# A change to a kernel

A Trainium2 kernel in raw Bass. Each change is traced through the code before it is run; then its result is given, and at the end why.

## The inputs

From the reference program:

~~~python
kernel_name = 'mk_gnn_resnorm_d1_gnn_r8_6ab0a4'
_drawn_inputs = setup_inputs
def setup_inputs(seed: int=0):
    np.random.seed(seed)
    _w = jnp.asarray
    def _rec_inputs():
        import jax
        import jax.numpy as jnp
        _gk = jax.random.key(seed)
        x = -0.0005121 + 1.001 * jax.random.normal(jax.random.fold_in(_gk, 1), (6250, 64), jnp.float32)
        src = jax.random.randint(jax.random.fold_in(_gk, 2), (200000,), 0, 6250, jnp.int32)
        dst = jax.random.randint(jax.random.fold_in(_gk, 3), (200000,), 0, 6250, jnp.int32)
        _o = jnp.argsort(dst, stable=True)
        src = src[_o]
        dst = dst[_o]
        return (x, src, dst)
    x, src, dst = _rec_inputs()
    def _L0_gnn_setup():
        import jax, jax.numpy as jnp
        import numpy as np
        N_NODES = 6250
        N_EDGES = 100000
        IN_CH = 64
        HID = 128
        OUT_CH = 64
        BN_EPS = 1e-05
        key = jax.random.key(seed)
        k = jax.random.split(key, 6)
        x = jax.random.normal(k[0], (N_NODES, IN_CH), dtype=jnp.float32)
        edge_index = jax.random.randint(k[1], (2, N_EDGES), 0, N_NODES, dtype=jnp.int64)
        gamma = jnp.ones((IN_CH,), dtype=jnp.float32)
        beta = jnp.zeros((IN_CH,), dtype=jnp.float32)
        W1 = jax.random.normal(k[2], (2 * IN_CH, HID), dtype=jnp.float32) * 0.05
        b1 = jnp.zeros((HID,), dtype=jnp.float32)
        W2 = jax.random.normal(k[3], (HID, OUT_CH), dtype=jnp.float32) * 0.05
        b2 = jnp.zeros((OUT_CH,), dtype=jnp.float32)
        return {'x': x, 'edge_index': edge_index, 'gamma': gamma, 'beta': beta, 'W1': W1, 'b1': b1, 'W2': W2, 'b2': b2}
    _L0_gnn_all = _L0_gnn_setup()
    _L0_gnn_in = {k: v for k, v in _L0_gnn_all.items() if k in ('gamma', 'beta', 'W1', 'b1', 'W2', 'b2')}
    del _L0_gnn_all
    return {'x': x, 'src': src, 'dst': dst, 'L0_gnn_gamma': _L0_gnn_in['gamma'], 'L0_gnn_beta': _L0_gnn_in['beta'], 'L0_gnn_W1': _L0_gnn_in['W1'], 'L0_gnn_b1': _L0_gnn_in['b1'], 'L0_gnn_W2': _L0_gnn_in['W2'], 'L0_gnn_b2': _L0_gnn_in['b2']}
def setup_inputs(seed=0):
    import zlib
    import numpy as np
    out = dict(_drawn_inputs(seed))
    spreads = {'L0_gnn_gamma': (1.0, 0.2),
     'L0_gnn_beta': (0.0, 0.504),
     'L0_gnn_b1': (0.0, 0.1),
     'L0_gnn_b2': (0.0, 0.1)}
    factors = {}
    for name, (base, spread) in spreads.items():
        noise = np.random.default_rng([zlib.crc32(name.encode()), seed]).standard_normal(out[name].shape)
        drawn = base * np.exp(spread * noise) if base else spread * noise
        out[name] = jnp.asarray(drawn.astype(out[name].dtype))
    for name, factor in factors.items():
        out[name] = (out[name] * factor).astype(out[name].dtype)
    return out
~~~

## The kernel

This version passes the check below. Parts that the changes do not touch are left out, as marked.

~~~python
import concourse.bass as bass
import concourse.mybir as mybir
import numpy as np
from contextlib import ExitStack
def edge_conv_program(nc, x, src, dst, gamma, beta, W1, b1, W2, b2, out):
    f32, i32, bf16 = mybir.dt.float32, mybir.dt.int32, mybir.dt.bfloat16
    ALU, ACT, AX = mybir.AluOpType, mybir.ActivationFunctionType, mybir.AxisListType
    P = 128
    N, C = x.shape
    E = src.shape[0]
    HID = W1.shape[1]
    TG = 4
    GE = TG * P
    SG = 7
    SE = SG * GE
    NSB = -(-E // (2 * SE)) * 2
    ITERS, IG = NSB // 2, 2 * SG
    EP = NSB * SE
    EC = EP // P
    TILES = EP // P
    GT = -(-E // P)
    TB = -(-TILES // P)
    FULL_T = E // P
    REST = E - FULL_T * P
    TA = (N - (P - 1)) // P
    NA = P * TA
    TL = -(-(N - NA) // P)
    PL = (N - NA) // TL
    NB = TA + TL
    NP = NB * P
    XR = N // 16 * 16
    ELAST = E - (P - 1) * EC
    WIDE = 112
    SCALE = -(2.0 ** 112)
    EPS = 1e-5
    CREDIT_ST, CREDIT_DMA = 2, 16
    ENDS_AT = [SG + 1, 2 * SG + 1]
    ENDS_SEEN = 2 * SG - 2
    assert PL * TL == N - NA and 0 < ELAST <= EC and TB * P >= TILES
    x_pad = nc.dram_tensor("x_pad", [NP + P, C], f32, kind="Internal").ap()
    keys_dram = nc.dram_tensor("keys_dram", [EP + 1], f32, kind="Internal").ap()
    run_dram = nc.dram_tensor("run_dram", [EP, C], f32, kind="Internal").ap()
    dst_dram = nc.dram_tensor("dst_dram", [EP], i32, kind="Internal").ap()
    ends_dram = nc.dram_tensor("ends_dram", [NP + P + 1], i32, kind="Internal").ap()
    ctx = ExitStack()
    with ctx:
        def sb(name, shape, dt=f32):
            return ctx.enter_context(nc.sbuf_tensor(name, shape, dt))
        def pb(name, shape, dt=f32):
            return ctx.enter_context(nc.psum_tensor(name, shape, dt))
        def sem(name):
            return ctx.enter_context(nc.semaphore(name))
        ident = sb("ident", [P, P])
        tri = sb("tri", [P, P])
        ones = sb("ones", [P, P])
        slot_col = sb("slot_col", [P, 1])
        sb_base = sb("sb_base", [P, NSB])
        zeros = sb("zeros", [P, C])
        zeros_i = sb("zeros_i", [P, NB + 1], i32)
        front_key = sb("front_key", [1, 1])
        src_t = sb("src_t", [P, TB, P], i32)
        src_f = sb("src_f", [P, TB, P])
        src_ix = sb("src_ix", [P, TB * P], i32)
        dst_r = sb("dst_r", [P, EC + 1], i32)
        keys = sb("keys", [P, EC])
        step = sb("step", [P, EC])
        win0 = sb("win0", [P, NSB + 1], i32)
        win_step = sb("win_step", [P, NSB])
        win_key = sb("win_key", [P, NSB])
        order_col = sb("order_col", [P, 4])
        order_min = sb("order_min", [1, 1])
        in_order = sb("in_order", [1, 1], i32)
        xn = sb("xn", [P, NB, C])
        xc = sb("xc", [P, NB, C])
# ... lines 75 to 86 left out
        bn = sb("bn", [P, 6])
        ix = [sb(f"ix{u}", [P, SG * TG], i32) for u in range(2)]
        xs = sb("xs", [P, IG, TG, C])
        kb2 = sb("kb2", [P, 2 * (SE + 1)])
        kb = [kb2[:, u * (SE + 1):(u + 1) * (SE + 1)] for u in range(2)]
        xwin = [sb(f"xwin{u}", [P, C]) for u in range(2)]
        xw = [sb(f"xw{u}", [P, 3, C], bf16) for u in range(2)]
        xw_rest = sb("xw_rest", [P, C])
        onehot = sb("onehot", [P, 2, GE], bf16)
        cnt = sb("cnt", [P, 2, SG])
        cnt_sb = sb("cnt_sb", [P, 2])
        cum_i = sb("cum_i", [P, 2], i32)
        reset = sb("reset", [C, SG, GE])
        feat = sb("feat", [P, 2, GE])
        hid = sb("hid", [HID, 2, GE])
        runmax = sb("runmax", [C, 2, GE])
        rows = [sb(f"rows{u}", [P, SG, TG * C]) for u in range(2)]
        assert NP <= 2 * (SE + 1)
        best = kb2[0:C, 0:NP]
        pair_ix = sb("pair_ix", [P, 2], i32)
        pair = sb("pair", [P, 2, C])
        dst_row = sb("dst_row", [1, P], i32)
# ... lines 109 to 119 left out
        ps_msg = pb("ps_msg", [P, 2, GE])
        ps_rows = pb("ps_rows", [P, 2, GE])
        CUM = slice(TG * C, TG * C + 1)
        assert TG * C + 1 <= GE
        ps_src = [ps_feat[:, 0, 0:P], ps_feat[:, 1, 0:P], ps_hid[:, 0, 0:P], ps_hid[:, 1, 0:P]]
        ps_order = ps_msg[0:1, 0, 0:P]
        ps_sum = ps_msg[:, 1, 0:C]
        ps_var = ps_rows[:, 0, 0:2]
        ps_bias = ps_rows[:, 1, 0:1]
        consts_ready = sem("consts_ready")
        zero_ready = sem("zero_ready")
        src_pad_ready, pads_ready = sem("src_pad_ready"), sem("pads_ready")
        src_in, src_pad_in = sem("src_in"), sem("src_pad_in")
        dst_in, x_in, win_in, par_in = sem("dst_in"), sem("x_in"), sem("win_in"), sem("par_in")
        xpad_out, keys_out, ends_zeroed = sem("xpad_out"), sem("keys_out"), sem("ends_zeroed")
        src_f_ready, src_ps, src_ix_ready = sem("src_f_ready"), sem("src_ps"), sem("src_ix_ready")
        keys_ready = sem("keys_ready")
        g_dst_out, g_dst_in, g_ix, g_pair_in = sem("g_dst_out"), sem("g_dst_in"), sem("g_ix"), sem("g_pair_in")
        g_feat_ps, g_feat, g_hid_ps, g_hid = sem("g_feat_ps"), sem("g_feat"), sem("g_hid_ps"), sem("g_hid")
        g_msg_ps, g_msg, g_merged = sem("g_msg_ps"), sem("g_msg"), sem("g_merged")
        g_rows_ps, g_rows, g_own, g_out = sem("g_rows_ps"), sem("g_rows"), sem("g_own"), sem("g_out")
        g_zero, g_zeroed = sem("g_zero"), sem("g_zeroed")
        order_ready, order_ps, flag_ready = sem("order_ready"), sem("order_ps"), sem("flag_ready")
# ... lines 143 to 145 left out
        wkey_ready = sem("wkey_ready")
        dve_step = sem("dve_step")
        ix_copied = sem("ix_copied")
        rows_in = [sem(f"rows_in{k}") for k in range(IG)]
        key_in = [sem(f"key_in{u}") for u in range(2)]
        xwin_in = [sem(f"xwin_in{u}") for u in range(2)]
        split_step = sem("split_step")
        onehot_ready, reset_ready = sem("onehot_ready"), sem("reset_ready")
# ... lines 154 to 156 left out
        rows_ps, rows_sb = sem("rows_ps"), sem("rows_sb")
        run_out = [sem(f"run_out{u}") for u in range(2)]
        cnt_ready, cum_ps, cum_ready, ends_out = sem("cnt_ready"), sem("cum_ps"), sem("cum_ready"), sem("ends_out")
        cuts = [0, TA // 4, TA // 2, TA * 3 // 4, TA, NB]
        CHUNKS = list(zip(cuts[:-1], cuts[1:]))
        NCH = len(CHUNKS)
        early_in, late_in, last_ready = sem("early_in"), sem("late_in"), sem("last_ready")
# ... lines 164 to 166 left out
        block = ctx.enter_context(nc.Block())
        def early(ap):
            return ap[0:NA].rearrange("(p t) c -> p t c", t=TA) if len(ap.shape) == 2 else ap[0:NA].rearrange("(p t) -> p t", t=TA)
        def late(ap, parts):
            of = ap[NA:NA + parts * TL]
            return of.rearrange("(p t) c -> p t c", t=TL) if len(ap.shape) == 2 else of.rearrange("(p t) -> p t", t=TL)
        def overlapped(ap, start, rows_, width, stride):
            return bass.AP(tensor=ap.tensor, offset=start, ap=[[stride, rows_], [1, width]])
        @block.sync
        def _(sp):
            nfull = FULL_T // P
            sp.dma_start(src_t[:, 0:nfull, :], src[0:nfull * P * P].rearrange("(b t i) -> t b i", t=P, i=P)).then_inc(src_in, 16)
            sp.wait_ge(src_pad_ready, 1)
            left = FULL_T - nfull * P
            sp.dma_start(src_t[0:left, nfull, :],
                         src[nfull * P * P:FULL_T * P].rearrange("(t i) -> t i", i=P)).then_inc(src_pad_in, 16)
            if REST:
                sp.dma_start(src_t[left:left + 1, nfull, 0:REST],
                             src[FULL_T * P:E].rearrange("(t i) -> t i", t=1)).then_inc(src_pad_in, 16)
            sp.wait_ge(pads_ready, 1)
            sp.dma_start(dst_r[0:WIDE, :], overlapped(dst, 0, WIDE, EC + 1, EC)).then_inc(dst_in, 16)
            sp.dma_start(dst_r[WIDE:P - 1, :], overlapped(dst, WIDE * EC, P - 1 - WIDE, EC + 1, EC)).then_inc(dst_in, 16)
            sp.dma_start(dst_r[P - 1:P, 0:ELAST], dst[(P - 1) * EC:E].rearrange("(p t) -> p t", p=1)).then_inc(dst_in, 16)
            sp.wait_ge(pads_ready, 3)
            sp.dma_start(xn[:, 0:TA, :], early(x)).then_inc(x_in, 16)
            sp.dma_start(xn[0:PL, TA:NB, :], late(x, PL)).then_inc(x_in, 16)
            sp.dma_start(x_pad[0:XR, :].rearrange("(a b) c -> a (b c)", a=16),
                         x[0:XR, :].rearrange("(a b) c -> a (b c)", a=16)).then_inc(xpad_out, 16)
            if XR < N:
                sp.dma_start(x_pad[XR:N, :], x[XR:N, :]).then_inc(xpad_out, 16)
            sp.wait_ge(zero_ready, 3)
            for n in range(N, NP + P, P):
                sp.dma_start(x_pad[n:min(n + P, NP + P), :], zeros[0:min(P, NP + P - n), :]).then_inc(xpad_out, 16)
            sp.dma_start(ends_dram[0:NP + P].rearrange("(p t) -> p t", p=P), zeros_i[:, 0:NB + 1]).then_inc(ends_zeroed, 16)
            sp.dma_start(ends_dram[NP + P:NP + P + 1].rearrange("(p t) -> p t", p=1), zeros_i[0:1, 0:1]).then_inc(ends_zeroed, 16)
            sp.dma_start(keys_dram[0:1].rearrange("(p t) -> p t", p=1), front_key[:, :]).then_inc(keys_out, 16)
            sp.wait_ge(keys_ready, 1)
            sp.dma_start(keys_dram[1:EP + 1].rearrange("(p t) -> p t", t=EC), keys[:, :]).then_inc(keys_out, 16)
            sp.wait_ge(keys_out, 32)
            sp.wait_ge(xpad_out, 16 * (1 + (XR < N) + -(-(NP + P - N) // P)))
            sp.wait_ge(flag_ready, 1)
            windowed = sp.value_load(in_order[0:1, 0:1], min_val=0, max_val=1)
            def load_early_ends():
                sp.dma_start(end_n[:, 0:TA], early(ends_dram[1:NP + 1])).then_inc(early_in, 16)
                sp.dma_start(end_p[:, 0:TA], early(ends_dram[0:NP])).then_inc(early_in, 16)
            def load_late_ends():
                sp.dma_start(end_n[:, TA:NB], late(ends_dram[1:NP + 1], P)).then_inc(late_in, 16)
                sp.dma_start(end_p[:, TA:NB], late(ends_dram[0:NP], P)).then_inc(late_in, 16)
            with sp.If(windowed == 1):
              with sp.Fori(0, ITERS) as it:
                  for u in range(2):
                      sp.wait_ge(reset_ready, it * IG + SG * (u + 1))
                      sp.dma_start(kb[u], keys_dram[bass.ds((it * 2 + u) * SE, SE + 1)].rearrange("(a e) -> a e", a=1)
                                   .to_broadcast([P, SE + 1])).then_inc(key_in[u], 16)
                      sp.wait_ge(split_step, it * 8 + 4 * (u + 1))
                      first = sp.value_load(win0[0:1, bass.ds(it * 2 + u, 1)], min_val=0, max_val=N)
                      sp.dma_start(xwin[u][:, :], x_pad[bass.ds(first, P), :]).then_inc(xwin_in[u], 16)
              sp.wait_ge(rows_sb, CREDIT_ST + (ITERS - 1) * IG + ENDS_SEEN - 3)
              load_early_ends()
              sp.wait_ge(ends_out, CREDIT_DMA + 32 * ITERS)
              load_late_ends()
            with sp.Else():
                sp.dma_start(dst_dram.rearrange("(p t) -> p t", t=EC), dst_r[:, 0:EC]).then_inc(g_dst_out, 16)
                sp.wait_ge(g_zero, 1)
                with sp.Fori(0, NSB) as s:
                    sp.dma_start(run_dram[bass.ds(s * SE, SE), :].rearrange("(g p t) c -> p g (t c)", p=P, t=TG),
                                 rows[0][:, :, :]).then_inc(g_zeroed, 16)
                sp.wait_ge(g_zeroed, 16 * NSB)
                sp.wait_ge(g_rows, NB)
                sp.wait_ge(g_own, 2)
                sp.dma_start(early(run_dram), agg[:, 0:TA, :]).then_inc(g_out, 16)
                sp.dma_start(late(run_dram, P), agg[:, TA:NB, :]).then_inc(g_out, 16)
                sp.dma_start(early(ends_dram[1:NP + 1]), own_end[:, 0:TA]).then_inc(g_out, 16)
                sp.dma_start(late(ends_dram[1:NP + 1], P), own_end[:, TA:NB]).then_inc(g_out, 16)
                sp.wait_ge(g_out, 64)
                load_early_ends()
# ... lines 243 to 251 left out
        def _(pool):
# ... lines 253 to 264 left out
            def gather(it):
                for u in range(2):
                    groups = it * IG + SG * (u + 1)
                    if not isinstance(groups, int):
                        groups = pool.to_reg(groups)
                    pool.wait_ge(src_ix_ready, TB)
                    pool.wait_ge(feat_ps, groups)
                    pool.wait_ge(ix_copied, groups)
                    for g in range(SG):
                        for t in range(TG):
                            col = g * TG + t
                            pool.indirect_dma_start(xs[:, u * SG + g, t, :], None, x[:, :],
                                                    bass.IndirectOffsetOnAxis(ap=ix[u][:, col:col + 1], axis=0))\
                                .then_inc(rows_in[u * SG + g], 16)
            def last_edges(t0, t1):
                pool.tensor_scalar(last_ix[:, t0:t1], end_n[:, t0:t1], -1.0, 0.0, ALU.add, ALU.max).then_inc(last_ready, 1)
            def gather_nodes(c):
                stored = run_dram[0:(NSB - 1) * SE if CHUNKS[c][1] <= TA else EP, :]
                for t in range(*CHUNKS[c]):
                    pool.indirect_dma_start(agg[:, t, :], None, stored,
                                            bass.IndirectOffsetOnAxis(ap=last_ix[:, t:t + 1], axis=0)).then_inc(agg_in[c], 16)
# ... lines 286 to 323 left out
        def _(act):
            def copy_ix(it, u):
                act.activation(ix[u][:, :], src_ix[:, bass.ds((it * 2 + u) * SG * TG, SG * TG)], ACT.Copy).then_inc(ix_copied, SG)
            act.wait_ge(pads_ready, 2)
            act.dma_start(win0[:, 1:NSB], bass.AP(tensor=dst.tensor, offset=SE, ap=[[0, P], [SE, NSB - 1], [1, 1]]),
                          allow_slow_non_contiguous=True).then_inc(win_in, 16)
            for h in range(2):
                act.dma_start(w_raw[h * C:(h + 1) * C, :], W1[C:2 * C, :]).then_inc(par_in, 16)
# ... lines 332 to 335 left out
            act.dma_start(b1c[:, :], b1.rearrange("(c a) -> c a", a=1)).then_inc(par_in, 16)
            act.dma_start(b2b[:, :], b2.rearrange("(a c) -> a c", a=1).to_broadcast([P, C])).then_inc(par_in, 16)
            act.sem_inc(rows_sb, CREDIT_ST)
            act.sem_inc(ends_out, CREDIT_DMA)
            for u in range(2):
                act.sem_inc(run_out[u], CREDIT_DMA)
            act.wait_ge(src_ix_ready, TB)
            for u in range(2):
                copy_ix(0, u)
            act.wait_ge(xc_ready, 1)
            act.activation(xc[:, :, :], xc[:, :, :], ACT.Square).then_inc(sq_ready, 1)
            act.wait_ge(std_in, 1)
            act.activation(bn[:, 2:3], bn[:, 1:2], ACT.Sqrt).then_inc(std_ready, 1)
            act.wait_ge(weights_ready, 1)
            act.wait_ge(ends_zeroed, 32)
            act.wait_ge(flag_ready, 1)
            windowed = act.value_load(in_order[0:1, 0:1], min_val=0, max_val=1)
            with act.If(windowed == 1):
                with act.Fori(0, ITERS) as it:
# ... lines 355 to 409 left out
        def _(dve):
            done = [0]
            def chain(ins):
                done[0] += 1
                ins.then_inc(dve_step, 1)
                dve.wait_ge(dve_step, done[0])
            dve.memset(dst_r[:, :], N).then_inc(pads_ready, 1)
            dve.memset(win0[:, :], N).then_inc(pads_ready, 1)
            dve.memset(xn[:, TA:NB, :], 0.0).then_inc(pads_ready, 1)
            dve.memset(zeros[:, :], 0.0).then_inc(zero_ready, 1)
            dve.memset(zeros_i[:, :], 0).then_inc(zero_ready, 1)
            dve.memset(front_key[:, :], -SCALE).then_inc(zero_ready, 1)
            dve.memset(runmax[:, 1, GE - 1:GE], SCALE)
            dve.memset(ones[:, :], 1.0).then_inc(zero_ready, 1)
            dve.sem_inc(reset_ready, IG)
            dve.sem_inc(split_step, 8)
            dve.sem_inc(g_merged, 1)
            dve.wait_ge(src_in, 16)
            dve.wait_ge(src_pad_in, 32 if REST else 16)
            dve.tensor_copy(src_f[:, :, :], src_t[:, :, :]).then_inc(src_f_ready, 1)
            for b in range(TB):
                dve.wait_ge(src_ps, b + 1)
                dve.tensor_copy(src_ix[:, b * P:(b + 1) * P], ps_src[b % 4]).then_inc(src_ix_ready, 1)
            dve.wait_ge(dst_in, 48)
            dve.tensor_scalar(keys[:, :], dst_r[:, 0:EC], SCALE, None, ALU.mult).then_inc(keys_ready, 1)
            chain(dve.tensor_tensor(step[:, :], dst_r[:, 1:EC + 1], dst_r[:, 0:EC], ALU.subtract))
            dve.wait_ge(win_in, 16)
            chain(dve.memset(win0[:, 0:1], 0))
            chain(dve.tensor_tensor(win_step[:, :], win0[:, 1:NSB + 1], win0[:, 0:NSB], ALU.subtract))
            chain(dve.tensor_reduce(order_col[:, 0:1], step[:, :], AX.X, ALU.min))
            chain(dve.tensor_reduce(order_col[:, 1:2], win_step[:, :], AX.X, ALU.max))
            chain(dve.tensor_scalar(order_col[:, 2:3], order_col[:, 1:2], -1.0, float(P - 1), ALU.mult, ALU.add))
            dve.tensor_tensor(order_col[:, 3:4], order_col[:, 0:1], order_col[:, 2:3], ALU.min).then_inc(order_ready, 1)
            dve.wait_ge(consts_ready, 6)
            dve.tensor_scalar(win_key[:, :], win0[:, 0:NSB], slot_col[:, :], SCALE, ALU.add, ALU.mult).then_inc(wkey_ready, 1)
            dve.wait_ge(order_ps, 1)
            chain(dve.tensor_reduce(order_min[:, :], ps_order, AX.X, ALU.min))
            dve.tensor_scalar(in_order[:, :], order_min[:, :], 0.0, None, ALU.is_ge).then_inc(flag_ready, 1)
            dve.wait_ge(x_in, 32)
            dve.tensor_reduce(part[:, 0, :], xn[:, 0:TA, :].rearrange("p t c -> p c t"), AX.X, ALU.add).then_inc(part_ready, 1)
            dve.tensor_reduce(part[:, 1, :], xn[:, TA:NB, :].rearrange("p t c -> p c t"), AX.X, ALU.add).then_inc(part_ready, 1)
            dve.wait_ge(sum_ps, 1)
            chain(dve.tensor_scalar(mean_b[:, :], ps_sum, 1.0 / N, None, ALU.mult))
            dve.tensor_tensor(xc[:, :, :], xn[:, :, :], mean_b[:, :].rearrange("p (a c) -> p a c", a=1).to_broadcast([P, NB, C]),
                              ALU.subtract).then_inc(xc_ready, 1)
            dve.wait_ge(sq_ready, 1)
            dve.tensor_reduce(part_sq[:, 0, :], xc[:, 0:TA, :].rearrange("p t c -> p c t"), AX.X, ALU.add).then_inc(part_ready, 1)
            dve.tensor_reduce(part_sq[:, 1, :], xc[:, TA:NB, :].rearrange("p t c -> p c t"), AX.X, ALU.add).then_inc(part_ready, 1)
            dve.wait_ge(var_ps, 1)
            dve.tensor_scalar(bn[:, 1:2], ps_var[:, 0:1], 1.0 / N, EPS, ALU.mult, ALU.add).then_inc(std_in, 1)
# ... lines 460 to 468 left out
            dve.wait_ge(bias_ps, 1)
            dve.tensor_tensor(bias1[:, :], ps_bias, b1c[:, :], ALU.add).then_inc(weights_ready, 1)
            dve.wait_ge(wkey_ready, 1)
            dve.wait_ge(flag_ready, 1)
            windowed = dve.value_load(in_order[0:1, 0:1], min_val=0, max_val=1)
            with dve.If(windowed == 1):
                with dve.Fori(0, ITERS) as it:
                    base = it * IG
                    for k in range(IG + 3):
                        if k < IG:
                            u, g = divmod(k, SG)
                            e0 = 1 + g * GE
                            if g == 0:
                                n0 = 8 + u * 4
                                dve.wait_ge(xwin_in[u], it * 16 + 16)
                                dve.tensor_copy(xw[u][:, 0, :], xwin[u][:, :]).then_inc(split_step, 1)
                                dve.wait_ge(split_step, it * 8 + (n0 + 1))
                                dve.tensor_tensor(xw_rest[:, :], xwin[u][:, :], xw[u][:, 0, :], ALU.subtract).then_inc(split_step, 1)
                                dve.wait_ge(split_step, it * 8 + (n0 + 2))
                                dve.tensor_copy(xw[u][:, 1, :], xw_rest[:, :]).then_inc(split_step, 1)
                                dve.wait_ge(split_step, it * 8 + (n0 + 3))
                                dve.tensor_tensor(xw[u][:, 2, :], xw_rest[:, :], xw[u][:, 1, :], ALU.subtract).then_inc(split_step, 1)
                                dve.wait_ge(key_in[u], it * 16 + 16)
                            if k >= 2:
                                dve.wait_ge(feat_ps, base + (IG + k - 1))
                            dve.tensor_scalar(onehot[:, k % 2, :], kb[u][:, e0:e0 + GE], win_key[:, bass.ds(it * 2 + u, 1)],
                                              0.0, ALU.is_equal, ALU.add, accum_out=cnt[:, u, g:g + 1]).then_inc(onehot_ready, 1)
                            dve.tensor_tensor(reset[:, g, :], kb[u][0:C, e0:e0 + GE], kb[u][0:C, e0 - 1:e0 - 1 + GE],
                                              ALU.subtract).then_inc(reset_ready, 1)
                            if g == SG - 1:
                                dve.wait_ge(onehot_ready, base + (k + 1))
                                dve.tensor_reduce(cnt_sb[:, u:u + 1], cnt[:, u, :], AX.X, ALU.add).then_inc(cnt_ready, 1)
                        if k in ENDS_AT:
                            u = ENDS_AT.index(k)
# ... lines 503 to 507 left out
                        if 0 <= j < IG:
# ... lines 509 to 514 left out
                            dve.tensor_tensor_scan(runmax[:, j % 2, :], reset[:, j % SG, :], ps_msg[0:C, j % 2, :],
                                                   runmax[:, (j + 1) % 2, GE - 1:GE], ALU.add, ALU.max).then_inc(run_ready, 1)
            with dve.Else():
                dve.memset(rows[0][:, :, :], 0.0).then_inc(g_zero, 1)
                dve.memset(best, SCALE).then_inc(g_msg, 1)
                with dve.Fori(0, GT) as i:
                    dve.wait_ge(g_dst_in, i * 32 + 32)
                    dve.wait_ge(g_msg_ps, i + 1)
                    dve.tensor_copy(msg[:, :], ps_msg[0:C, 0, 0:P]).then_inc(g_msg, 1)
                    with dve.Fori(0, P) as e:
                        node = dve.value_load(dst_row[0:1, bass.ds(e, 1)], min_val=0, max_val=N)
                        dve.wait_ge(g_msg, i + 2)
                        dve.wait_ge(g_merged, i * P + e + 1)
                        dve.tensor_tensor(best[:, bass.ds(node, 1)], best[:, bass.ds(node, 1)], msg[:, bass.ds(e, 1)],
                                          ALU.max).then_inc(g_merged, 1)
            for c, (t0, t1) in enumerate(CHUNKS):
                sl, ch = slice(t0, t1), t1 - t0
                dve.wait_ge(early_in if t1 <= TA else late_in, 32)
                dve.tensor_tensor(valid[:, sl], end_n[:, sl], end_p[:, sl], ALU.is_gt)
                def over(ap):
                    return ap.rearrange("p (t a) -> p t a", a=1).to_broadcast([P, ch, C])
# ... lines 536 to 544 left out
                chain(dve.tensor_reduce(var[:, sl], xc[:, sl, :], AX.X, ALU.add))
                dve.tensor_scalar(var[:, sl], var[:, sl], 1.0 / C, EPS, ALU.mult, ALU.add).then_inc(tail_var, 1)
                dve.wait_ge(tail_std, c + 1)
                chain(dve.reciprocal(var[:, sl], mu[:, sl]))
                dve.tensor_tensor(agg[:, sl, :], xn[:, sl, :], over(var[:, sl]), ALU.mult).then_inc(tail_out, 1)
        @block.tensor
        def _(pe):
            pe.sem_inc(feat_ps, IG)
            pe.wait_ge(consts_ready, 6)
            pe.wait_ge(src_f_ready, 1)
            for b in range(TB):
                if b >= 4:
                    pe.wait_ge(src_ix_ready, b - 3)
                pe.transpose(ps_src[b % 4], src_f[:, b, :], ident[:, :]).then_inc(src_ps, 1)
            pe.wait_ge(src_ix_ready, TB)
            pe.wait_ge(order_ready, 1)
            pe.transpose(ps_order, order_col[:, 3:4], ident[:, :]).then_inc(order_ps, 1)
            pe.wait_ge(zero_ready, 4)
            pe.wait_ge(part_ready, 2)
            pe.matmul(ps_sum, ones[:, :], part[:, 0, :], start=True, stop=False)
            pe.matmul(ps_sum, ones[0:PL, :], part[0:PL, 1, :], start=False, stop=True).then_inc(sum_ps, 1)
            pe.wait_ge(part_ready, 4)
            for col, of in ((0, part_sq), (1, part)):
# ... lines 568 to 637 left out
_INS = ["x", "src", "dst", "L0_gnn_gamma", "L0_gnn_beta", "L0_gnn_W1", "L0_gnn_b1", "L0_gnn_W2", "L0_gnn_b2"]
def kernel(**inputs):
# ... lines 640 to 643 left out
    for name in _INS:
        a = np.ascontiguousarray(inputs[name])
        arrays[f"in_{name}"] = a
        args.append(nc.dram_tensor(f"in_{name}", a.shape, mybir.dt.from_np(a.dtype), kind="ExternalInput").ap())
    out = nc.dram_tensor("out_0", inputs["x"].shape, mybir.dt.float32, kind="ExternalOutput").ap()
# ... lines 649 to 652 left out
~~~

## The check

Each version is built for the chip and then run in the instruction-level simulator with its race detector on. The run must end, and the outputs must be finite and agree with the reference within bounds. A version can fail by a data race, a semaphore race, a deadlock, NaN or inf, wrong values, a read of memory that it has not written, or a refusal by the build. The simulator fills memory that was never written with NaN and refuses most reads of bytes that still belong to an earlier tile.

## Change 1, to the kernel above

~~~diff
--- before.py
+++ after.py
@@ -16,7 +16,6 @@
     NSB = -(-E // (2 * SE)) * 2
     ITERS, IG = NSB // 2, 2 * SG
     EP = NSB * SE
-    EC = EP // P
     TILES = EP // P
     GT = -(-E // P)
     TB = -(-TILES // P)
@@ -29,16 +28,16 @@
     NB = TA + TL
     NP = NB * P
     XR = N // 16 * 16
-    ELAST = E - (P - 1) * EC
-    WIDE = 112
+    ELAST = E - (NSB - 1) * SE
+    SMID = (NSB - 2) // 16 * 16
     SCALE = -(2.0 ** 112)
     EPS = 1e-5
     CREDIT_ST, CREDIT_DMA = 2, 16
     ENDS_AT = [SG + 1, 2 * SG + 1]
-    ENDS_SEEN = 2 * SG - 2
-    assert PL * TL == N - NA and 0 < ELAST <= EC and TB * P >= TILES
+    ENDS_SEEN = SG + 3
+    assert PL * TL == N - NA and 0 < ELAST <= SE and TB * P >= TILES and FULL_T >= P >= 2 * SG * TG
     x_pad = nc.dram_tensor("x_pad", [NP + P, C], f32, kind="Internal").ap()
-    keys_dram = nc.dram_tensor("keys_dram", [EP + 1], f32, kind="Internal").ap()
+    keys_dram = nc.dram_tensor("keys_dram", [NSB, SE + 1], bf16, kind="Internal").ap()
     run_dram = nc.dram_tensor("run_dram", [EP, C], f32, kind="Internal").ap()
     dst_dram = nc.dram_tensor("dst_dram", [EP], i32, kind="Internal").ap()
     ends_dram = nc.dram_tensor("ends_dram", [NP + P + 1], i32, kind="Internal").ap()
@@ -57,18 +56,18 @@
         sb_base = sb("sb_base", [P, NSB])
         zeros = sb("zeros", [P, C])
         zeros_i = sb("zeros_i", [P, NB + 1], i32)
-        front_key = sb("front_key", [1, 1])
         src_t = sb("src_t", [P, TB, P], i32)
         src_f = sb("src_f", [P, TB, P])
         src_ix = sb("src_ix", [P, TB * P], i32)
-        dst_r = sb("dst_r", [P, EC + 1], i32)
-        keys = sb("keys", [P, EC])
-        step = sb("step", [P, EC])
-        win0 = sb("win0", [P, NSB + 1], i32)
-        win_step = sb("win_step", [P, NSB])
-        win_key = sb("win_key", [P, NSB])
-        order_col = sb("order_col", [P, 4])
-        order_min = sb("order_min", [1, 1])
+        dst_r = sb("dst_r", [NSB, SE + 2], i32)
+        win_col = sb("win_col", [NSB, 1])
+        keys = sb("keys", [NSB, SE + 1], bf16)
+        step = sb("step", [NSB, SE + 1], bf16)
+        win0 = sb("win0", [1, NSB + 1], i32)
+        win_step = sb("win_step", [1, NSB])
+        slot_key = sb("slot_key", [P, 1])
+        order_col = sb("order_col", [NSB, 1])
+        order = sb("order", [1, 4])
         in_order = sb("in_order", [1, 1], i32)
         xn = sb("xn", [P, NB, C])
         xc = sb("xc", [P, NB, C])
@@ -87,8 +86,8 @@
         bn = sb("bn", [P, 6])
         ix = [sb(f"ix{u}", [P, SG * TG], i32) for u in range(2)]
         xs = sb("xs", [P, IG, TG, C])
-        kb2 = sb("kb2", [P, 2 * (SE + 1)])
-        kb = [kb2[:, u * (SE + 1):(u + 1) * (SE + 1)] for u in range(2)]
+        KB0 = 16
+        kb = [sb(f"kb{u}", [P, KB0 + SE], bf16) for u in range(2)]
         xwin = [sb(f"xwin{u}", [P, C]) for u in range(2)]
         xw = [sb(f"xw{u}", [P, 3, C], bf16) for u in range(2)]
         xw_rest = sb("xw_rest", [P, C])
@@ -96,13 +95,12 @@
         cnt = sb("cnt", [P, 2, SG])
         cnt_sb = sb("cnt_sb", [P, 2])
         cum_i = sb("cum_i", [P, 2], i32)
-        reset = sb("reset", [C, SG, GE])
+        reset = sb("reset", [C, SG, GE], bf16)
         feat = sb("feat", [P, 2, GE])
         hid = sb("hid", [HID, 2, GE])
         runmax = sb("runmax", [C, 2, GE])
         rows = [sb(f"rows{u}", [P, SG, TG * C]) for u in range(2)]
-        assert NP <= 2 * (SE + 1)
-        best = kb2[0:C, 0:NP]
+        best = sb("best", [C, NP])
         pair_ix = sb("pair_ix", [P, 2], i32)
         pair = sb("pair", [P, 2, C])
         dst_row = sb("dst_row", [1, P], i32)
@@ -122,14 +120,14 @@
         CUM = slice(TG * C, TG * C + 1)
         assert TG * C + 1 <= GE
         ps_src = [ps_feat[:, 0, 0:P], ps_feat[:, 1, 0:P], ps_hid[:, 0, 0:P], ps_hid[:, 1, 0:P]]
-        ps_order = ps_msg[0:1, 0, 0:P]
+        ps_order = ps_msg[0:1, 0, 0:NSB]
         ps_sum = ps_msg[:, 1, 0:C]
         ps_var = ps_rows[:, 0, 0:2]
         ps_bias = ps_rows[:, 1, 0:1]
         consts_ready = sem("consts_ready")
         zero_ready = sem("zero_ready")
         src_pad_ready, pads_ready = sem("src_pad_ready"), sem("pads_ready")
-        src_in, src_pad_in = sem("src_in"), sem("src_pad_in")
+        src_first, src_in, src_pad_in = sem("src_first"), sem("src_in"), sem("src_pad_in")
         dst_in, x_in, win_in, par_in = sem("dst_in"), sem("x_in"), sem("win_in"), sem("par_in")
         xpad_out, keys_out, ends_zeroed = sem("xpad_out"), sem("keys_out"), sem("ends_zeroed")
         src_f_ready, src_ps, src_ix_ready = sem("src_f_ready"), sem("src_ps"), sem("src_ix_ready")
@@ -157,7 +155,7 @@
         rows_ps, rows_sb = sem("rows_ps"), sem("rows_sb")
         run_out = [sem(f"run_out{u}") for u in range(2)]
         cnt_ready, cum_ps, cum_ready, ends_out = sem("cnt_ready"), sem("cum_ps"), sem("cum_ready"), sem("ends_out")
-        cuts = [0, TA // 4, TA // 2, TA * 3 // 4, TA, NB]
+        cuts = [0, TA - 30, TA - 16, TA - 6, TA, NB]
         CHUNKS = list(zip(cuts[:-1], cuts[1:]))
         NCH = len(CHUNKS)
         early_in, late_in, last_ready = sem("early_in"), sem("late_in"), sem("last_ready")
@@ -175,7 +173,10 @@
         @block.sync
         def _(sp):
             nfull = FULL_T // P
-            sp.dma_start(src_t[:, 0:nfull, :], src[0:nfull * P * P].rearrange("(b t i) -> t b i", t=P, i=P)).then_inc(src_in, 16)
+            sp.dma_start(src_t[:, 0, :], src[0:P * P].rearrange("(t i) -> t i", i=P)).then_inc(src_first, 16)
+            if nfull > 1:
+                sp.dma_start(src_t[:, 1:nfull, :],
+                             src[P * P:nfull * P * P].rearrange("(b t i) -> t b i", t=P, i=P)).then_inc(src_in, 16)
             sp.wait_ge(src_pad_ready, 1)
             left = FULL_T - nfull * P
             sp.dma_start(src_t[0:left, nfull, :],
@@ -183,26 +184,28 @@
             if REST:
                 sp.dma_start(src_t[left:left + 1, nfull, 0:REST],
                              src[FULL_T * P:E].rearrange("(t i) -> t i", t=1)).then_inc(src_pad_in, 16)
-            sp.wait_ge(pads_ready, 1)
-            sp.dma_start(dst_r[0:WIDE, :], overlapped(dst, 0, WIDE, EC + 1, EC)).then_inc(dst_in, 16)
-            sp.dma_start(dst_r[WIDE:P - 1, :], overlapped(dst, WIDE * EC, P - 1 - WIDE, EC + 1, EC)).then_inc(dst_in, 16)
-            sp.dma_start(dst_r[P - 1:P, 0:ELAST], dst[(P - 1) * EC:E].rearrange("(p t) -> p t", p=1)).then_inc(dst_in, 16)
-            sp.wait_ge(pads_ready, 3)
+            sp.wait_ge(pads_ready, 2)
+            sp.dma_start(dst_r[0:1, 1:SE + 2], overlapped(dst, 0, 1, SE + 1, SE)).then_inc(dst_in, 16)
+            if SMID:
+                sp.dma_start(dst_r[1:1 + SMID, :], overlapped(dst, SE - 1, SMID, SE + 2, SE)).then_inc(dst_in, 16)
+            sp.dma_start(dst_r[1 + SMID:NSB - 1, :],
+                         overlapped(dst, (1 + SMID) * SE - 1, NSB - 2 - SMID, SE + 2, SE)).then_inc(dst_in, 16)
+            sp.dma_start(dst_r[NSB - 1:NSB, 0:ELAST + 1], overlapped(dst, E - ELAST - 1, 1, ELAST + 1, SE)).then_inc(dst_in, 16)
+            sp.wait_ge(pads_ready, 4)
             sp.dma_start(xn[:, 0:TA, :], early(x)).then_inc(x_in, 16)
             sp.dma_start(xn[0:PL, TA:NB, :], late(x, PL)).then_inc(x_in, 16)
             sp.dma_start(x_pad[0:XR, :].rearrange("(a b) c -> a (b c)", a=16),
                          x[0:XR, :].rearrange("(a b) c -> a (b c)", a=16)).then_inc(xpad_out, 16)
             if XR < N:
                 sp.dma_start(x_pad[XR:N, :], x[XR:N, :]).then_inc(xpad_out, 16)
-            sp.wait_ge(zero_ready, 3)
+            sp.wait_ge(zero_ready, 2)
             for n in range(N, NP + P, P):
                 sp.dma_start(x_pad[n:min(n + P, NP + P), :], zeros[0:min(P, NP + P - n), :]).then_inc(xpad_out, 16)
             sp.dma_start(ends_dram[0:NP + P].rearrange("(p t) -> p t", p=P), zeros_i[:, 0:NB + 1]).then_inc(ends_zeroed, 16)
             sp.dma_start(ends_dram[NP + P:NP + P + 1].rearrange("(p t) -> p t", p=1), zeros_i[0:1, 0:1]).then_inc(ends_zeroed, 16)
-            sp.dma_start(keys_dram[0:1].rearrange("(p t) -> p t", p=1), front_key[:, :]).then_inc(keys_out, 16)
             sp.wait_ge(keys_ready, 1)
-            sp.dma_start(keys_dram[1:EP + 1].rearrange("(p t) -> p t", t=EC), keys[:, :]).then_inc(keys_out, 16)
-            sp.wait_ge(keys_out, 32)
+            sp.dma_start(keys_dram, keys[:, :]).then_inc(keys_out, 16)
+            sp.wait_ge(keys_out, 16)
             sp.wait_ge(xpad_out, 16 * (1 + (XR < N) + -(-(NP + P - N) // P)))
             sp.wait_ge(flag_ready, 1)
             windowed = sp.value_load(in_order[0:1, 0:1], min_val=0, max_val=1)
@@ -216,8 +219,8 @@
               with sp.Fori(0, ITERS) as it:
                   for u in range(2):
                       sp.wait_ge(reset_ready, it * IG + SG * (u + 1))
-                      sp.dma_start(kb[u], keys_dram[bass.ds((it * 2 + u) * SE, SE + 1)].rearrange("(a e) -> a e", a=1)
-                                   .to_broadcast([P, SE + 1])).then_inc(key_in[u], 16)
+                      sp.dma_start(kb[u][:, KB0 - 1:KB0 + SE],
+                                   keys_dram[bass.ds(it * 2 + u, 1), :].to_broadcast([P, SE + 1])).then_inc(key_in[u], 16)
                       sp.wait_ge(split_step, it * 8 + 4 * (u + 1))
                       first = sp.value_load(win0[0:1, bass.ds(it * 2 + u, 1)], min_val=0, max_val=N)
                       sp.dma_start(xwin[u][:, :], x_pad[bass.ds(first, P), :]).then_inc(xwin_in[u], 16)
@@ -226,7 +229,7 @@
               sp.wait_ge(ends_out, CREDIT_DMA + 32 * ITERS)
               load_late_ends()
             with sp.Else():
-                sp.dma_start(dst_dram.rearrange("(p t) -> p t", t=EC), dst_r[:, 0:EC]).then_inc(g_dst_out, 16)
+                sp.dma_start(dst_dram.rearrange("(s e) -> s e", e=SE), dst_r[:, 1:SE + 1]).then_inc(g_dst_out, 16)
                 sp.wait_ge(g_zero, 1)
                 with sp.Fori(0, NSB) as s:
                     sp.dma_start(run_dram[bass.ds(s * SE, SE), :].rearrange("(g p t) c -> p g (t c)", p=P, t=TG),
@@ -267,7 +270,7 @@
                     groups = it * IG + SG * (u + 1)
                     if not isinstance(groups, int):
                         groups = pool.to_reg(groups)
-                    pool.wait_ge(src_ix_ready, TB)
+                    pool.wait_ge(ix_copied, 2 * SG)
                     pool.wait_ge(feat_ps, groups)
                     pool.wait_ge(ix_copied, groups)
                     for g in range(SG):
@@ -324,8 +327,8 @@
         def _(act):
             def copy_ix(it, u):
                 act.activation(ix[u][:, :], src_ix[:, bass.ds((it * 2 + u) * SG * TG, SG * TG)], ACT.Copy).then_inc(ix_copied, SG)
-            act.wait_ge(pads_ready, 2)
-            act.dma_start(win0[:, 1:NSB], bass.AP(tensor=dst.tensor, offset=SE, ap=[[0, P], [SE, NSB - 1], [1, 1]]),
+            act.wait_ge(pads_ready, 3)
+            act.dma_start(win0[:, 1:NSB], bass.AP(tensor=dst.tensor, offset=SE, ap=[[0, 1], [SE, NSB - 1], [1, 1]]),
                           allow_slow_non_contiguous=True).then_inc(win_in, 16)
             for h in range(2):
                 act.dma_start(w_raw[h * C:(h + 1) * C, :], W1[C:2 * C, :]).then_inc(par_in, 16)
@@ -339,15 +342,13 @@
             act.sem_inc(ends_out, CREDIT_DMA)
             for u in range(2):
                 act.sem_inc(run_out[u], CREDIT_DMA)
-            act.wait_ge(src_ix_ready, TB)
-            for u in range(2):
-                copy_ix(0, u)
             act.wait_ge(xc_ready, 1)
             act.activation(xc[:, :, :], xc[:, :, :], ACT.Square).then_inc(sq_ready, 1)
             act.wait_ge(std_in, 1)
             act.activation(bn[:, 2:3], bn[:, 1:2], ACT.Sqrt).then_inc(std_ready, 1)
             act.wait_ge(weights_ready, 1)
             act.wait_ge(ends_zeroed, 32)
+            act.wait_ge(src_ix_ready, TB)
             act.wait_ge(flag_ready, 1)
             windowed = act.value_load(in_order[0:1, 0:1], min_val=0, max_val=1)
             with act.If(windowed == 1):
@@ -413,38 +414,47 @@
                 done[0] += 1
                 ins.then_inc(dve_step, 1)
                 dve.wait_ge(dve_step, done[0])
-            dve.memset(dst_r[:, :], N).then_inc(pads_ready, 1)
+            dve.wait_ge(src_first, 16)
+            dve.tensor_copy(src_f[:, 0, :], src_t[:, 0, :]).then_inc(src_f_ready, 1)
+            dve.wait_ge(src_ps, 1)
+            for u in range(2):
+                dve.tensor_copy(ix[u][:, :], ps_src[0][:, u * SG * TG:(u + 1) * SG * TG]).then_inc(ix_copied, SG)
+            chain(dve.memset(dst_r[:, :], N))
+            dve.memset(dst_r[0:1, 0:1], -1).then_inc(pads_ready, 2)
             dve.memset(win0[:, :], N).then_inc(pads_ready, 1)
             dve.memset(xn[:, TA:NB, :], 0.0).then_inc(pads_ready, 1)
             dve.memset(zeros[:, :], 0.0).then_inc(zero_ready, 1)
             dve.memset(zeros_i[:, :], 0).then_inc(zero_ready, 1)
-            dve.memset(front_key[:, :], -SCALE).then_inc(zero_ready, 1)
             dve.memset(runmax[:, 1, GE - 1:GE], SCALE)
             dve.memset(ones[:, :], 1.0).then_inc(zero_ready, 1)
             dve.sem_inc(reset_ready, IG)
             dve.sem_inc(split_step, 8)
             dve.sem_inc(g_merged, 1)
-            dve.wait_ge(src_in, 16)
+            dve.tensor_copy(src_ix[:, 0:P], ps_src[0]).then_inc(src_ix_ready, 1)
+            if FULL_T // P > 1:
+                dve.wait_ge(src_in, 16)
             dve.wait_ge(src_pad_in, 32 if REST else 16)
-            dve.tensor_copy(src_f[:, :, :], src_t[:, :, :]).then_inc(src_f_ready, 1)
-            for b in range(TB):
+            dve.tensor_copy(src_f[:, 1:TB, :], src_t[:, 1:TB, :]).then_inc(src_f_ready, 1)
+            for b in range(1, TB):
                 dve.wait_ge(src_ps, b + 1)
                 dve.tensor_copy(src_ix[:, b * P:(b + 1) * P], ps_src[b % 4]).then_inc(src_ix_ready, 1)
-            dve.wait_ge(dst_in, 48)
-            dve.tensor_scalar(keys[:, :], dst_r[:, 0:EC], SCALE, None, ALU.mult).then_inc(keys_ready, 1)
-            chain(dve.tensor_tensor(step[:, :], dst_r[:, 1:EC + 1], dst_r[:, 0:EC], ALU.subtract))
+            dve.wait_ge(dst_in, 64 if SMID else 48)
+            chain(dve.tensor_copy(win_col[:, :], dst_r[:, 1:2]))
+            chain(dve.memset(win_col[0:1, :], 0.0))
+            dve.tensor_scalar(keys[:, :], dst_r[:, 0:SE + 1], win_col[:, :], SCALE, ALU.subtract, ALU.mult).then_inc(keys_ready, 1)
+            chain(dve.tensor_tensor(step[:, :], dst_r[:, 1:SE + 2], dst_r[:, 0:SE + 1], ALU.subtract))
+            dve.tensor_reduce(order_col[:, :], step[:, :], AX.X, ALU.min).then_inc(order_ready, 1)
             dve.wait_ge(win_in, 16)
             chain(dve.memset(win0[:, 0:1], 0))
             chain(dve.tensor_tensor(win_step[:, :], win0[:, 1:NSB + 1], win0[:, 0:NSB], ALU.subtract))
-            chain(dve.tensor_reduce(order_col[:, 0:1], step[:, :], AX.X, ALU.min))
-            chain(dve.tensor_reduce(order_col[:, 1:2], win_step[:, :], AX.X, ALU.max))
-            chain(dve.tensor_scalar(order_col[:, 2:3], order_col[:, 1:2], -1.0, float(P - 1), ALU.mult, ALU.add))
-            dve.tensor_tensor(order_col[:, 3:4], order_col[:, 0:1], order_col[:, 2:3], ALU.min).then_inc(order_ready, 1)
+            chain(dve.tensor_reduce(order[:, 0:1], win_step[:, :], AX.X, ALU.max))
+            chain(dve.tensor_scalar(order[:, 1:2], order[:, 0:1], -1.0, float(P - 1), ALU.mult, ALU.add))
+            dve.wait_ge(order_ps, 1)
+            chain(dve.tensor_reduce(order[:, 2:3], ps_order, AX.X, ALU.min))
+            chain(dve.tensor_tensor(order[:, 3:4], order[:, 1:2], order[:, 2:3], ALU.min))
+            dve.tensor_scalar(in_order[:, :], order[:, 3:4], 0.0, None, ALU.is_ge).then_inc(flag_ready, 1)
             dve.wait_ge(consts_ready, 6)
-            dve.tensor_scalar(win_key[:, :], win0[:, 0:NSB], slot_col[:, :], SCALE, ALU.add, ALU.mult).then_inc(wkey_ready, 1)
-            dve.wait_ge(order_ps, 1)
-            chain(dve.tensor_reduce(order_min[:, :], ps_order, AX.X, ALU.min))
-            dve.tensor_scalar(in_order[:, :], order_min[:, :], 0.0, None, ALU.is_ge).then_inc(flag_ready, 1)
+            dve.tensor_scalar(slot_key[:, :], slot_col[:, :], SCALE, None, ALU.mult).then_inc(wkey_ready, 1)
             dve.wait_ge(x_in, 32)
             dve.tensor_reduce(part[:, 0, :], xn[:, 0:TA, :].rearrange("p t c -> p c t"), AX.X, ALU.add).then_inc(part_ready, 1)
             dve.tensor_reduce(part[:, 1, :], xn[:, TA:NB, :].rearrange("p t c -> p c t"), AX.X, ALU.add).then_inc(part_ready, 1)
@@ -477,7 +487,7 @@
                     for k in range(IG + 3):
                         if k < IG:
                             u, g = divmod(k, SG)
-                            e0 = 1 + g * GE
+                            e0 = KB0 + g * GE
                             if g == 0:
                                 n0 = 8 + u * 4
                                 dve.wait_ge(xwin_in[u], it * 16 + 16)
@@ -491,8 +501,8 @@
                                 dve.wait_ge(key_in[u], it * 16 + 16)
                             if k >= 2:
                                 dve.wait_ge(feat_ps, base + (IG + k - 1))
-                            dve.tensor_scalar(onehot[:, k % 2, :], kb[u][:, e0:e0 + GE], win_key[:, bass.ds(it * 2 + u, 1)],
-                                              0.0, ALU.is_equal, ALU.add, accum_out=cnt[:, u, g:g + 1]).then_inc(onehot_ready, 1)
+                            dve.tensor_scalar(onehot[:, k % 2, :], kb[u][:, e0:e0 + GE], slot_key[:, :], 0.0,
+                                              ALU.is_equal, ALU.add, accum_out=cnt[:, u, g:g + 1]).then_inc(onehot_ready, 1)
                             dve.tensor_tensor(reset[:, g, :], kb[u][0:C, e0:e0 + GE], kb[u][0:C, e0 - 1:e0 - 1 + GE],
                                               ALU.subtract).then_inc(reset_ready, 1)
                             if g == SG - 1:
@@ -516,7 +526,7 @@
                                                    runmax[:, (j + 1) % 2, GE - 1:GE], ALU.add, ALU.max).then_inc(run_ready, 1)
             with dve.Else():
                 dve.memset(rows[0][:, :, :], 0.0).then_inc(g_zero, 1)
-                dve.memset(best, SCALE).then_inc(g_msg, 1)
+                dve.memset(best[:, :], SCALE).then_inc(g_msg, 1)
                 with dve.Fori(0, GT) as i:
                     dve.wait_ge(g_dst_in, i * 32 + 32)
                     dve.wait_ge(g_msg_ps, i + 1)
@@ -551,15 +561,15 @@
         def _(pe):
             pe.sem_inc(feat_ps, IG)
             pe.wait_ge(consts_ready, 6)
-            pe.wait_ge(src_f_ready, 1)
             for b in range(TB):
+                pe.wait_ge(src_f_ready, 1 if b == 0 else 2)
                 if b >= 4:
                     pe.wait_ge(src_ix_ready, b - 3)
                 pe.transpose(ps_src[b % 4], src_f[:, b, :], ident[:, :]).then_inc(src_ps, 1)
             pe.wait_ge(src_ix_ready, TB)
             pe.wait_ge(order_ready, 1)
-            pe.transpose(ps_order, order_col[:, 3:4], ident[:, :]).then_inc(order_ps, 1)
-            pe.wait_ge(zero_ready, 4)
+            pe.transpose(ps_order, order_col[:, :], ident[0:NSB, 0:NSB]).then_inc(order_ps, 1)
+            pe.wait_ge(zero_ready, 3)
             pe.wait_ge(part_ready, 2)
             pe.matmul(ps_sum, ones[:, :], part[:, 0, :], start=True, stop=False)
             pe.matmul(ps_sum, ones[0:PL, :], part[0:PL, 1, :], start=False, stop=True).then_inc(sum_ps, 1)
~~~

### Trace

Step 1. Hunks in order.
- Constants: EC goes; ELAST, SMID, ENDS_SEEN and the assert change; `keys_dram` becomes [NSB, SE+1] bf16.
- SBUF: `dst_r`, `keys`, `step` are laid out per superblock; `win_col`, `slot_key`, `order` are new; `win0` has one partition; `kb` and `reset` become bf16; `best` gets its own tensor.
- `ps_order` narrows; semaphore `src_first` is new; `cuts` move.
- SP: split src load, new dst loads, new counts, new key store and broadcast, new `dst_dram` store.
- Pool: gather waits on `ix_copied`. ACT: the first `copy_ix` calls go, and a wait moves.
- DVE: first indices, keys and order test are rebuilt; the one-hot uses `slot_key`. PE: `src_f_ready` waits, a smaller transpose, `zero_ready` 3.

Step 2. Numbers: N=6250, E=200000, SE=3584, NSB=56, ITERS=28, IG=14, EP=200704, TB=13, FULL_T=1562, REST=64, TA=47, NA=6016, NB=49, NP=6272. ELAST = 200000 − 55·3584 = 2880 and SMID = 48. FULL_T ≥ 128 ≥ 56, so the assert holds.

Step 3. Do the dst loads cover each row? Row 0 takes dst 0..3584 into columns 1..3585, and column 0 holds −1. Row s takes s·SE−1..(s+1)·SE, 3586 values. Rows 1..48 and 49..54 are two DMAs, the second of 54−48=6 rows. Row 54 ends at dst[197120]. Row 55 starts at 200000−2880−1=197119 and takes 2881 values, to 199999; the rest stays N. Four DMAs give `dst_in` 64, matching the wait. The memset of N is chained before the −1, which adds 2 to `pads_ready`; SP waits for 2, ACT for 3 after `win0`, SP for 4 after `xn`. Every byte has a writer and every count agrees.

Step 4. Are bf16 keys exact? Key = (dst − win_col)·−2^112, with `win_col` row s = dst[s·SE] and row 0 zeroed, each write chained before the pointer-scalar read. The flag requires every `win_step` ≤ 127, including N − win0[55] through `win0[:, NSB]`=N. Relative keys therefore lie in −127..127, with column 0 the negative side; integers of that size times a power of two fit bf16's 8 significant bits. `slot_key` is slot·−2^112 with slots 0..127, so `is_equal` matches as before; slot 0 compares zeros. Row 0 column 0 gives +2^112, the old `front_key`. In the unwindowed case 6250·2^112 is still finite.

Step 5. `reset` is the difference of neighbouring keys, again at most 127·2^112 in magnitude and exact in bf16. Column 0 carries the previous edge in this window's own base, so the boundary difference is right. The scan still sees the same float values. The PSUM operand of the scan stays a single one.

Step 6. Key traffic. `kb[u][:, 15:3600]` receives 3585 elements; reads begin at e0−1=15 for g=0 and end at 16+3584=3600 for g=6. A start at byte 30 is element aligned, which the Trainium skill's SBUF page makes the rule. `keys_out` now has one DMA, 16, and SP waits 16 before the broadcasts.

Step 7. Start order. SP issues `src_first` first; DVE copies block 0 and sets `src_f_ready` 1; PE, after `consts_ready` 6, transposes into `ps_src[0]`; DVE copies columns 0:28 and 28:56 into `ix`. Could this be a cycle? PE's b=1 needs `src_f_ready` 2, which DVE gives after copying `src_ix[:, 0:P]`, needing only `src_ps` 1 and the loads. The loads need `src_pad_ready`, from Pool. What Pool does before its constants is left out; the printed lines show no cycle.

Step 8. PSUM: `ps_src[0]` is read three times by DVE. PE rewrites it at b=4 after `src_ix_ready` 1, which is the third read. Banks b=1..3 are other banks, as `pe.wait_ge(src_ix_ready, b - 3)` requires afterwards. No collision.

Step 9. `ix_copied`: DVE adds 7 twice, the same total that ACT's removed prologue added. Pool first waits for 14, so no partial value picks the wrong half. ACT's own later additions follow its waits on `src_ix_ready` TB and `flag_ready`, both raised by DVE afterwards. Pool reads `ix`, not `src_ix`, in the gather, so dropping its TB wait loses nothing printed. ACT keeps its TB wait before its loop.

Step 10. Order test. `order_col` [56,1] transposed with ident[0:56,0:56] gives [1,56] in `ps_order`. `order_ready` follows the reduce; DVE waits `order_ps` before reading PSUM; each of order 0..3 is chained, the last chain sitting just before `in_order`. A bf16 `step` keeps its sign under rounding, so the minimum's sign is right. `flag_ready` follows the chained `win0` writes, so SP's value_load reads settled bytes.

Step 11. `zero_ready`: zeros, zeros_i, ones make 3; SP waits 2, PE 3. Left-out waits on this semaphore cannot be checked. `wkey_ready` still precedes the DVE loop, so `slot_key` is visible.

Step 12. ENDS_SEEN 12→10: SP's wait becomes 2+378+7=387. Are the early ends complete then? Early covers nodes below 6016, about edge 192512, while window 54 starts at edge 193536, some twelve standard deviations later, so windows 54 and 55 do not write there. The stores of iteration 26 must be done; the ACT wait that ties `rows_sb` to `ends_out` is left out. SP's formula uses the same constant, and 10 still lies between ENDS_AT 8 and 15. Nothing printed breaks it.

Step 13. `cuts` are [0,17,31,41,47,49]: ascending, five chunks, the early/late split still at 47. The gather and tail loops take their bounds from CHUNKS.

Step 14. Space: dst_r/keys/step +9864, kb −14280, best +25088, reset −7168, win_key −224, about +13 KB. The total cannot be formed with lines left out; the printed large tensors leave margin under the 208 KiB. `best` is set by `dve.memset(best[:, :], SCALE)` before use, and slicing a tensor works where an AP slice did.

Step 15. General path: `dst_r[:, 1:SE+1]` into "(s e)" gives flat edge order, 56·3584=200704=EP. Sound.

Step 16. No fault follows from the printed lines. The riskiest access is the early load of the ends at the moved ENDS_SEEN, closed as far as printed by `sp.wait_ge(rows_sb, CREDIT_ST + (ITERS - 1) * IG + ENDS_SEEN - 3)`; next is bf16 key equality, closed by the flag's bound of 127. The forecast is a pass, with the left-out waits as the remaining doubt.

Verdict before the run: it passes the check (chance of passing: 77 in 100).

### Result

The version passed the check.

## Why change 1 passed

A near version deadlocked:

~~~text
DeadlockException: Deadlock detected!
simulate(): machine quiescent with 14 timeline(s) still parked — deadlock:
  The program has branches, so an instruction said to be still to come may never run.
  Core 0: PE is stuck at I-1950 (EventSemaphore, just before kernel.py:574): zero_ready (Sem101) is 3 and must be >= 4. Everything found on this core that adds to it has run; DVE I-1402 (Memset, kernel.py:429) is the last in program order.
  Core 0: DVE is stuck at I-1464 (TensorScalarPtr, kernel.py:462): sum_ps (Sem139) is 0 and must be >= 1.
~~~

From that version to this one:

~~~diff
--- before.py
+++ after.py
@@ -570,5 +570,5 @@
             pe.wait_ge(order_ready, 1)
             pe.transpose(ps_order, order_col[:, :], ident[0:NSB, 0:NSB]).then_inc(order_ps, 1)
-            pe.wait_ge(zero_ready, 4)
+            pe.wait_ge(zero_ready, 3)
             pe.wait_ge(part_ready, 2)
             pe.matmul(ps_sum, ones[:, :], part[:, 0, :], start=True, stop=False)
~~~

The change removes `front_key` and with it one of the four increments of `zero_ready`. The printed increments that remain are the memsets of `zeros`, `zeros_i` and `ones`, three in all, with `ones` last in DVE's program order. Every printed wait had to be recounted: SP now has `sp.wait_ge(zero_ready, 2)`, enough for `zeros` and `zeros_i`, and PE has `pe.wait_ge(zero_ready, 3)`, which also covers the `ones` that its matmul reads next.

The near version left PE at 4. Its message says exactly that: `zero_ready` is 3 and must be >= 4, and everything found that adds to it has run, the last being a DVE Memset. PE therefore never reaches the matmul that increments `sum_ps`, and DVE stays at `dve.wait_ge(sum_ps, 1)` with `sum_ps` at 0. The only differing line is that wait.

The rule comes from the code and the message: a wait must not ask for more than the remaining increments can add up to. In the kernel before the change the 4 was right, because the memset of `front_key` supplied the fourth increment.

On a chip. No chip run of this version is shown, and a pass in the simulator leaves that open.

The trace in hindsight. The deciding step is 11: "zeros, zeros_i, ones make 3; SP waits 2, PE 3". The recounts agree: dst rows, `pads_ready` 4, `ix_copied` 14, the wait of 387, and the listed space changes, 13,280 bytes in all. Steps 7, 9, 11 and 12 rest in part on left-out lines (Pool's constants, other waits, the ACT wait behind `rows_sb`). Step 14's margin holds for the printed tensors, which add up to about 168,000 bytes a partition against 208 KiB; the left-out tensors are not counted. The pass settles, for this input and the simulator, the space, the start order and any left-out `zero_ready` wait on the path that ran. It does not settle early loading of the ends for other edge distributions, or the branch not taken; both not run.

To carry over. When a change removes an instruction that increments a counting semaphore, list the increments left and lower every wait on that semaphore, on each engine, to the count that covers what it reads.
